# A change to a kernel

A Trainium2 kernel in raw Bass. Each change is traced through the code before it is run; then its result is given, and at the end why.

## The inputs

From the reference program:

~~~python
kernel_name = 'mk_vit_tower_d1_tok_img512_r4_0ab9c4'
~~~

The reference program's inputs, by name, type and shape:

~~~text
x: float32 [128, 3, 224, 224]
L0_tok_W: float32 [128, 2352]
L0_tok_b: float32 [128]
L0_tok_class_token: float32 [1, 128]
L0_tok_pos_embed: float32 [65, 128]
L0_attn_W_c: float32 [256, 128]
L0_ffn_ln_in_g: float32 [128]
L0_ffn_ln_in_b: float32 [128]
L0_ffn_router_w: float32 [128, 16]
L0_ffn_router_b: float32 [16]
L0_ffn_ew1: float32 [16, 128, 512]
L0_ffn_eb1: float32 [16, 512]
L0_ffn_ew2: float32 [16, 512, 128]
L0_ffn_eb2: float32 [16, 128]
L0_ffn_sw1: float32 [128, 256]
L0_ffn_sb1: float32 [256]
L0_ffn_sw2: float32 [256, 128]
L0_ffn_sb2: float32 [128]
L0_ffn_ff_ln_g: float32 [128]
L0_ffn_ff_ln_b: float32 [128]
L0_ffn_ff_w1: float32 [128, 512]
L0_ffn_ff_b1: float32 [512]
L0_ffn_ff_w2: float32 [512, 128]
L0_ffn_ff_b2: float32 [128]
~~~

## The kernel

This version passes the check below. Parts that the changes do not touch are left out, as marked.

~~~python
from contextlib import ExitStack
import numpy as np
import concourse.bass as bass
from concourse import mybir
F32 = mybir.dt.float32
F32R = mybir.dt.float32r
BF16 = mybir.dt.bfloat16
U32 = mybir.dt.uint32
I32 = mybir.dt.int32
ALU = mybir.AluOpType
ACT = mybir.ActivationFunctionType
AX = mybir.AxisListType
P = 128
D = 128
BATCH, CH, IMG, PATCH = 128, 3, 224, 28
NP = IMG // PATCH
SEQ = NP * NP
KROWS = CH * PATCH
PATCH_TILES = BATCH * SEQ // P
TILES = PATCH_TILES + 1
GT = 4
GTOK = GT * P
GIMG = GTOK // SEQ
GROUPS = PATCH_TILES // GT
TOKENS = TILES * P
E, DH, DS = 16, 512, 256
EC, SC = DH // P, DS // P
TOPK = 2
TEMP = 0.7
SHARED = 0.25
EPS = 1e-5
EROWS = 256
EH = EROWS // P
CAP = -(-TOKENS // EROWS) * EROWS + EROWS
EXPERT_TILES = (TOKENS * TOPK + E * (EROWS - 1)) // EROWS
SPARE_TILES = EXPERT_TILES - TOKENS * TOPK // EROWS
ZROWS = E * CAP + SPARE_TILES * EROWS
MAIN = 21
BLOCKS = ((0, 32), (32, 64), (64, KROWS))
EXTRA = PATCH - MAIN
W_TILES = -(-MAIN // 4)
FOURTH = 96
assert MAIN == len(BLOCKS) * EXTRA and MAIN % 4 == 1
QUADS = MAIN // 4
UNITS = QUADS + 1
HALVES = 2
HTOK, HIMG = GTOK // HALVES, GIMG // HALVES
N_LOADS = 18
C_ID, C_MASK, C_CLS, C_KEEP, C_IOTA, C_PREF, C_BASE, C_TILE = 0, 128, 192, 193, 194, 210, 338, 354
C_END = C_TILE + 1
# ... lines 51 to 55 left out
V_LG, V_LB, V_FG, V_FB, V_TB = V_FB2 + 1, V_FB2 + 2, V_FB2 + 3, V_FB2 + 4, V_FB2 + 5
V_END = V_TB + 1
# ... lines 58 to 70 left out
def build(nc, consts, x, tok_w, tok_b, cls_tok, pos, w_c, ln_g, ln_b, r_w, r_b, ew1, eb1, ew2, eb2,
          sw1, sb1, sw2, sb2, f_g, f_b, fw1, fb1, fw2, fb2, out):
    with ExitStack() as ctx:
        def sb(name, shape, dt=F32):
            return ctx.enter_context(nc.sbuf_tensor(name, shape, dt))
        def sem(name):
            return ctx.enter_context(nc.semaphore(name))
        def dram(name, shape, dt=F32):
            return nc.dram_tensor(name, shape, dt, kind="Internal").ap()
# ... lines 80 to 89 left out
        neghalf = sb("neghalf", [P, 2 * GT])
# ... lines 91 to 103 left out
        XCOLS = GIMG * NP * IMG
        XZ = XCOLS // 4
        region = sb("region", [P, 2 * XCOLS])
        xb = [region[:, u * XCOLS:(u + 1) * XCOLS] for u in range(2)]
        wnat = region[:, XCOLS:XCOLS + CH * PATCH * PATCH].rearrange("h (c y x) -> h c y x", c=CH, y=PATCH)
        wlaid = region[:, XCOLS + CH * PATCH * PATCH:XCOLS + CH * PATCH * PATCH + P * MAIN]\
            .rearrange("h (r s) -> h r s", s=MAIN)
        carved = [0]
        def carve(n):
            carved[0] += n
            assert carved[0] <= 2 * XCOLS
            return region[:, carved[0] - n:carved[0]]
        W = EC * P
# ... lines 117 to 147 left out
        def tm(name):
            return sb(name, [P, GT, D])
# ... lines 150 to 159 left out
        a_bd = tm("a_bd")
# ... lines 161 to 194 left out
        nt = sb("nt", [P, E])
# ... lines 196 to 204 left out
        tail = sb("tail", [1, E], I32)
        zeros = sb("zeros", [P, EH * D])
        zsrc = zeros[:, :].rearrange("p (h d) -> p h d", h=EH)
        bank = [ctx.enter_context(nc.psum_tensor(f"bank{i}", [P, 512], F32)) for i in range(8)]
        def tiles_of(b, w=D):
            return bank[b][:, 0:GT * w].rearrange("p (t d) -> p t d", t=GT)
        pa = bank[0]
        t1, t2, s_ps, t3 = tiles_of(2), bank[3], tiles_of(1), bank[5]
        c_ps, w_ps, t4, t5 = bank[2], bank[3], tiles_of(4), bank[5]
        l_ps = bank[6][:, 0:GT * E].rearrange("p (t e) -> p t e", t=GT)
        p_ps = bank[7][:, 0:(GT + 1) * E].rearrange("p (t e) -> p t e", t=GT + 1)
        w_laid, pads_zeroed = sem("w_laid"), sem("pads_zeroed")
        ld_id, ld_const, ld_w = sem("ld_id"), sem("ld_const"), sem("ld_w")
        memset_done, dve_setup = sem("memset_done"), sem("dve_setup")
        cls_var, cls_rstd, xcls_ready = sem("cls_var"), sem("cls_rstd"), sem("xcls_ready")
        setup_t, wp_t = sem("setup_t"), sem("wp_t")
        cols_ready, xclsT_ready = sem("cols_ready"), sem("xclsT_ready")
        xact_ready, block_moved, xunit_used = sem("xact_ready"), sem("block_moved"), sem("xunit_used")
        gap_zeroed = [sem(f"gap_zeroed{u}") for u in range(2)]
        wp_ready = sem("wp_ready")
        x_loaded = [[sem(f"x_loaded{k}{u}") for u in range(HALVES)] for k in range(2)]
        hF_ready, t1_done, h_ready = sem("hF_ready"), sem("t1_done"), sem("h_ready")
        var1_ready, rstd1_ready, xh_ready, vp_ready = sem("var1_ready"), sem("rstd1_ready"), sem("xh_ready"), sem("vp_ready")
        t2_done, xT_ready, s_done, smax_ready = sem("t2_done"), sem("xT_ready"), sem("s_done"), sem("smax_ready")
        e_ready, a_ready, t3_done, aT_ready = sem("e_ready"), sem("a_ready"), sem("t3_done"), sem("aT_ready")
# ... lines 230 to 262 left out
        A_STEPS, R_STEPS = 7, 16
        FF_BANK = (0, 5, 1, 2)
        DVE_STEPS, DVE_STEPS3 = A_STEPS + R_STEPS, 3
        def bc(ap, shape):
            return ap.to_broadcast(shape)
        def groups(eng, first, last, body):
            assert (last - first) % 2 == 0
            with eng.Fori(0, (last - first) // 2) as i:
                for j in range(first, first + 2):
                    body(i * 2 + j, j % 2, i + j // 2)
        def one(body, g):
            body(g, g % 2, g // 2)
        def plain(eng):
            eng.sem_inc(wait_carried, 1)
        def col(n):
            return cols[:, n:n + 1]
        def half(k, u):
            return xb[k].rearrange("p (u t x) -> p u t x", u=HALVES, x=PATCH)[:, u]
        def block_parts(k, u, n):
            lo, hi = BLOCKS[n]
            buf = half(k, u)
            return buf[FOURTH:FOURTH + hi - lo, :, n * EXTRA:(n + 1) * EXTRA], buf[lo:hi, :, MAIN:PATCH]
        def units_before(g, u):
            return g * (HALVES * UNITS) + u * UNITS
        def zero_tails(eng, first):
            eng.wait_ge(tail_ready, 1)
            with eng.Fori(0, E // 8) as e:
                rows = [eng.value_load(tail[0:1, bass.ds(e * 4 + (first + n), 1)], min_val=0, max_val=ZROWS - EROWS)
                        for n in range(4)]
                for row in rows:
                    eng.dma_start(z_rows[bass.ds(row, EROWS)].rearrange("(h p) d -> p h d", p=P), zsrc)\
                       .then_inc(tails_zeroed, 16)
        block = ctx.enter_context(nc.Block())
        @block.sync
        def _(sp):
            def load_x(g, k, u):
                for b in range(u * HIMG, (u + 1) * HIMG):
                    dst = xb[k][0:KROWS].rearrange("p (b n w) -> p b n w", b=GIMG, n=NP)[:, b]
                    for c in range(CH):
                        src = x[bass.ds(g * GIMG + b, 1), c].rearrange("o (n y) w -> y (o n) w", y=PATCH)
                        sp.dma_start(dst[c:KROWS:CH], src).then_inc(x_loaded[k][u], 16)
            def reload_x(g, k, u):
                sp.wait_ge(xact_ready, units_before(g - 2, u + 1))
                load_x(g, k, u)
            def stores(r, k, h, nt=GT):
                tile = r * GT - GT if nt == GT else PATCH_TILES
                sp.wait_ge(hT_ready, r + 1)
                sp.dma_start(ht_dram[:, bass.ds(tile, nt)],
                             hT[:, 0:nt * P].rearrange("p (t c) -> p t c", t=nt)).then_inc(hT_free, 16)
                sp.wait_ge(r_ready, r + 1)
                sp.dma_start(r_dram[:, bass.ds(tile, nt)], rr[:, 0:nt]).then_inc(r_free, 16)
            sp.dma_start(cst[:, :], consts).then_inc(ld_id, 16)
            sp.dma_start(wnat, tok_w.rearrange("h (c y x) -> h c y x", c=CH, y=PATCH)).then_inc(ld_w, 16)
            def zero_gaps(k):
                for lo, hi in ((KROWS, FOURTH), (FOURTH + BLOCKS[-1][1] - BLOCKS[-1][0], P)):
                    n = zeros.shape[1]
                    dst = xb[k][lo:hi].rearrange("p (r c) -> p r c", c=n)
                    sp.dma_start(dst, zeros[lo:hi, :].unsqueeze(1).to_broadcast([hi - lo, XCOLS // n, n])).then_inc(gap_zeroed[k], 16)
            load_x(0, 0, 0)
            load_x(0, 0, 1)
            sp.wait_ge(memset_done, 2)
            zero_gaps(0)
            sp.wait_ge(wp_t, W_TILES)
            zero_gaps(1)
            load_x(1, 1, 0)
            load_x(1, 1, 1)
            for s in range(2, SPARE_TILES):
                at = E * CAP + s * EROWS
                sp.dma_start(z_rows[at:at + EROWS].rearrange("(h p) d -> p h d", p=P), zsrc).then_inc(spare_zeroed, 16)
            def step(g, k, h, nt=GT):
                reload_x(g + 2, k, 0)
                stores(g - 1, 1 - k, h - 1 + k, nt)
                reload_x(g + 2, k, 1)
# ... lines 336 to 344 left out
            def expert_weights(j, n):
                ex = sp.value_load(ejc[0:1, bass.ds(j, 1)], min_val=0, max_val=E - 1)
                sp.wait_ge(w1l_ready, j - 3) if n >= 4 else None
                sp.dma_start(w1b[n % 4], ew1[bass.ds(ex, 1)].rearrange("o d h -> d (o h)")).then_inc(w1_loaded[n % 4], 16)
                sp.wait_ge(down_done, j - 3) if n >= 4 else None
                sp.dma_start(w2b[n % 4], ew2[bass.ds(ex, 1)].rearrange("o (c p) d -> p (o c) d", p=P))\
                  .then_inc(w2_loaded[n % 4], 16)
            def first_row(j):
                return sp.value_load(rowj[0:1, bass.ds(j, 1)], min_val=0, max_val=ZROWS - EROWS)
            def expert_rows(j, n, row=None):
                row = first_row(j) if row is None else row
                sp.wait_ge(tin_done, j - 3) if n >= 4 else None
                sp.dma_start(zin[n % 4], z_rows[bass.ds(row, EROWS)].rearrange("(h p) d -> p h d", p=P))\
                  .then_inc(zin_loaded[n % 4], 16)
            def expert_loads(j, n):
                expert_rows(j, n)
                expert_weights(j, n)
# ... lines 362 to 376 left out
            for dst, src in ((sw1_t, sw1), (sw2_t, sw2.rearrange("(c p) d -> p c d", p=P)), (fw1_t, fw1),
                             (fw2_t, fw2.rearrange("(c p) d -> p c d", p=P))):
                sp.dma_start(dst, src).then_inc(w3_loaded, 16)
            for q in range(2):
                sp.dma_start(ht3[q], ht_dram[:, q * GT:(q + 1) * GT].rearrange("p t c -> p (t c)")).then_inc(ht_loaded[q], 16)
# ... lines 382 to 390 left out
            def load_ht(q, k, n, nt=GT):
                sp.wait_ge(u_done, n)
                sp.dma_start(ht3[k][:, 0:nt * P].rearrange("p (t c) -> p t c", t=nt),
                             ht_dram[:, bass.ds(q * GT, nt)]).then_inc(ht_loaded[k], 16)
            def store_out(q, nt=GT):
                sp.wait_ge(out_ready, q + 2)
                res = r_res.rearrange("p (t d) -> p t d", d=D)
                for t in range(nt):
                    if nt == GT:
                        dst = out[bass.ds(q * GIMG + 2 * t, 2), 1:SEQ + 1]
                    else:
                        dst = out[:, 0]
                    sp.dma_start(dst, res[:, bass.ds(q * GT + t, 1)].rearrange("p o d -> p (o d)"))\
                      .then_inc(out_stored, 16)
            def step3(q, k, h):
                store_out(q)
                load_ht(q + 5, (k + 5) % 2, q * 6 + 12)
# ... lines 408 to 418 left out
        def _(act):
# ... lines 420 to 430 left out
            for dst, src in loads:
                act.dma_start(dst, src).then_inc(ld_const, 16)
            act.wait_ge(ld_w, 16)
            act.wait_ge(pads_zeroed, 1)
            for c in range(1, CH):
                act.activation(wlaid[:, c:KROWS:CH], wnat[:, c, :, 0:MAIN], ACT.Copy).then_inc(w_laid, 1)
            for b in range(W_TILES):
                n = min(4, MAIN - 4 * b)
                act.wait_ge(wp_t, b + 1)
                act.activation(wp[:, 4 * b:4 * b + n].rearrange("p x h -> p (x h)"), bank[b][:, 0:n * P], ACT.Copy)\
                   .then_inc(wp_ready, 1)
# ... lines 442 to 446 left out
            act.wait_ge(cols_ready, 1)
            def copy_units(g, k, lo, hi):
                for n in range(lo, hi):
                    u, i = divmod(n, UNITS)
                    for j in range(len(BLOCKS)):
                        if 4 * i <= j * EXTRA < 4 * i + 4:
                            act.wait_ge(block_moved, g * (HALVES * len(BLOCKS)) + (u * len(BLOCKS) + j + 1))
                    if n >= UNITS or not (isinstance(g, int) and g == 0):
                        act.wait_ge(xunit_used, units_before(g, u - 1) + (i + 1))
# ... lines 456 to 462 left out
            def take_patch(g):
                act.wait_ge(xunit_used, units_before(g, HALVES))
                act.activation(hF[:, :], pa[:, :], ACT.Identity, bias=col(V_TB)).then_inc(hF_ready, 1)
            def take_x(g):
                act.wait_ge(t2_done, g + 1)
                act.activation(xT, t2[:, :], ACT.Copy)
                act.activation(xs[:, :, 0:SEQ - 1], t2[:, :].rearrange("p (i s) -> p i s", s=SEQ)[:, :, 0:SEQ - 1],
                               ACT.Copy).then_inc(xT_ready, 1)
            def take_z(g, k, h, nt=GT):
                if not (isinstance(g, int) and g == 0):
                    act.wait_ge(hT_free, g * 16)
                act.wait_ge(t5_done, g + 1)
                act.activation(hT[:, 0:nt * P], t5[:, 0:nt * P], ACT.Identity, scale=col(V_LG), bias=col(V_LB))\
                   .then_inc(hT_ready, 1)
            def take_r(g, k, h, nt=GT):
                if not (isinstance(g, int) and g == 0):
                    act.wait_ge(r_free, g * 16)
                act.wait_ge(rs_ready, g + 1)
                for t in range(nt):
                    ins = act.activation(rr[:, t], h2[:, t], ACT.Identity, scale=rs1[:, t:t + 1], bias=rs2[:, t:t + 1])
                ins.then_inc(r_ready, 1)
            def take_s(g):
                act.wait_ge(smax_ready, g + 1)
                act.activation(s_t[:, :, :], s_t[:, :, :], ACT.Exp).then_inc(e_ready, 1)
            def route_b(g, nt=GT):
                act.wait_ge(gate_ready, g + 1)
                act.activation(d18[:, 0:nt], d18[:, 0:nt], ACT.Exp, scale=1.0 / TEMP).then_inc(gexp_ready, 1)
            def take_a(g):
                act.wait_ge(t3_done, g + 1)
                act.activation(aT[:, :], t3[:, :], ACT.Copy).then_inc(aT_ready, 1)
            def take_c(g):
                act.wait_ge(c_done, g + 1)
                act.activation(cT[:, :], c_ps[:, :], ACT.Copy).then_inc(cT_ready, 1)
            def take_w(g, nt=GT):
                act.wait_ge(w_done, g + 1)
                act.activation(th[:, 0:nt * P], w_ps[:, 0:nt * P], ACT.Tanh, scale=0.5).then_inc(th_ready, 1)
            def body(g, k, h, ahead=2, nt=GT):
                def high(lo, hi):
                    if ahead:
                        copy_units(g + 1, 1 - k, lo, hi)
                def high_next(lo, hi):
                    if ahead > 1:
                        copy_units(g + 2, k, lo, hi)
                high(4, 5)
                take_x(g)
                high(5, 7)
                take_s(g)
                high(7, 9)
                take_a(g)
                high(9, 10)
                take_c(g)
                take_z(g, k, h, nt)
                high(10, 12)
                take_r(g, k, h, nt)
                route_b(g, nt)
                if ahead:
                    take_patch(g + 1)
                high_next(0, 1)
                take_w(g + 1)
                high_next(1, 4)
# ... lines 523 to 536 left out
            def take_in(j, n):
                act.wait_ge(h2l_ready, j - 1) if n > 1 else None
                act.wait_ge(tin_done, j + 1)
                act.activation(h2T[n % 2], bank[0][:, 0:EROWS], ACT.Identity, scale=col(V_LG), bias=col(V_LB))\
                   .then_inc(h2T_ready, 1)
            def silus(j, n, ahead=True):
                ex = act.value_load(ejc[0:1, bass.ds(j, 1)], min_val=0, max_val=E - 1)
                bias = [cols[:, bass.ds(ex * EC + c, 1)] for c in range(EC)]
                for c in range(EC):
                    if c == 2 and ahead:
                        take_in(j + 1, n + 1)
                    act.wait_ge(up_done, j * EC + c + 1)
                    act.activation(ehT[n % 2][:, c], bank[1 + c][:, 0:EROWS], ACT.Silu, bias=bias[c])\
                       .then_inc(eh_ready, 1)
            act.wait_ge(tab_ready, 1)
            act.wait_ge(memset_done, 2)
            act.activation(spare[:, :], neghalf[:, 0:1], ACT.Silu)
            take_in(0, 0)
            for j in range(4):
                silus(j, j)
            with act.Fori(1, EXPERT_TILES // 4 - 1) as i:
                act.activation(spare[:, :], neghalf[:, 0:1], ACT.Silu)
                for n in range(4):
                    silus(i * 4 + n, 4 + n)
            for j in range(EXPERT_TILES - 4, EXPERT_TILES):
                silus(j, j, ahead=j + 1 < EXPERT_TILES)
            def silu3(n, b, dst, bias, w):
                act.wait_ge(u_done, n + 1)
                act.activation(dst[:, 0:w], bank[b][:, 0:w], ACT.Silu, bias=bias).then_inc(u_used, 1)
            def sh_silu(q, n, nt=GT):
                for c in range(SC):
                    silu3(n + c, (4 + c) % 3, shs[:, c], col(V_SB1 + c), nt * P)
            def sh_out(q, nt=GT):
                act.wait_ge(shd_done, q + 1)
                act.activation(shF[:, 0:nt * P], bank[3][:, 0:nt * P], ACT.Identity, scale=SHARED, bias=sb2q[:, 0:1])\
                   .then_inc(shF_ready, 1)
            def z_in(q, nt=GT):
                act.wait_ge(tz_done, q + 1)
                act.activation(h4T[:, 0:nt * P], bank[5][:, 0:nt * P], ACT.Identity, scale=col(V_FG), bias=col(V_FB))
                act.activation(h4h[:, 0:nt * P], bank[5][:, 0:nt * P], ACT.Identity, scale=col(V_FG), bias=col(V_FB))\
                   .then_inc(h4T_ready, 1)
            def ff_silu(q, n, nt=GT):
                for c in range(EC):
                    silu3(n + c, FF_BANK[c], ffs[:, c], col(V_FB1 + c), nt * P)
            def ff_out(q, nt=GT):
                act.wait_ge(ffd_done, q + 1)
                act.activation(oF[:, 0:nt * P], bank[4][:, 0:nt * P], ACT.Identity, bias=col(V_FB2)).then_inc(oF_ready, 1)
            def ht_high(q, k, h, nt=GT):
                act.wait_ge(ht_loaded[k], h * 16 + 16)
                act.activation(hth[:, 0:nt * P], ht3[k][:, 0:nt * P], ACT.Copy).then_inc(hth_ready, 1)
# ... lines 587 to 593 left out
            def step3(q, k, h, sh3=GT, sh2=GT, z1=GT, now=GT, n=None):
                n = q * 6 + 6 if n is None else n
                if sh3:
                    ht_high(q + 3, 1 - k, h + (k + 3) // 2, sh3)
                ff_silu(q, n, now)
                if sh2:
                    sh_out(q + 2, sh2)
                if z1:
                    z_in(q + 1, z1)
                ff_out(q, now)
                if sh3:
                    sh_silu(q + 3, n + 4, sh3)
# ... lines 606 to 608 left out
            last = (GROUPS - 3) * 6 + 12
            step3(GROUPS - 2, 0, GROUPS // 2 - 1, sh3=0, sh2=1, n=last)
            step3(GROUPS - 1, 1, GROUPS // 2 - 1, sh3=0, sh2=0, z1=1, n=last + EC)
            step3(GROUPS, 0, GROUPS // 2, sh3=0, sh2=0, z1=0, now=1, n=last + 2 * EC)
        @block.gpsimd
        def _(pool):
            pool.memset(neghalf[:, :], -0.5).then_inc(memset_done, 1)
            def rstd(var_ready, n, dst, var, ready):
                pool.wait_ge(var_ready, n)
                pool.tensor_tensor(dst, var, neghalf[:, 0:var.shape[1]], ALU.pow).then_inc(ready, 1)
            pool.wait_ge(memset_done, 2)
            for u in range(2):
                at = E * CAP + u * EROWS
                pool.dma_start(z_rows[at:at + EROWS].rearrange("(h p) d -> p h d", p=P), zsrc).then_inc(z_free[u], 16)
            rstd(cls_var, 1, rstd1[:, 0:1], var1[:, 0:1], cls_rstd)
            def scatter(r, k, nt=GT):
                pool.wait_ge(z_ready, r + 1)
                pool.wait_ge(pos_ready, r + 1)
                plain(pool)
                for t in range(nt):
                    for s in range(TOPK):
                        n = t * TOPK + s
                        pool.indirect_dma_start(z_rows, bass.IndirectOffsetOnAxis(posg[k][:, n:n + 1], 0),
                                                z[k][:, t], None).then_inc(z_free[k], 16)
            def norms(g):
                rstd(var1_ready, g + 1, rstd1[:, :], var1[:, :], rstd1_ready)
                rstd(var2_ready, g + 1, rstd2[:, :], var2[:, :], rstd2_ready)
            def step(g, k, h):
                norms(g)
                scatter(g - 1, 1 - k)
# ... lines 639 to 644 left out
            scatter(GROUPS, 0)
            pool.wait_ge(past_ready, 1)
            pool.tensor_tensor(past, past, bc(dsh[:, :].unsqueeze(1), [P, TILES * TOPK, E]), ALU.mult)\
                .then_inc(shift_ready, 1)
            def store_y(j, n):
                pool.wait_ge(yout_ready, j + 1)
                plain(pool)
                pool.dma_start(y_rows[bass.ds(j * EROWS, EROWS)].rearrange("(h p) d -> p h d", p=P), yout[n % 2])\
                    .then_inc(y_free[n % 2], 16)
# ... lines 654 to 658 left out
            for k in range(2):
                pool.wait_ge(y_free[k], 16 * (EXPERT_TILES // 2))
            def gather(q, k, s, nt=GT, lo=0):
                if lo == 0:
                    if s == 0:
                        pool.wait_ge(idx_ready, q + 1)
                    if not (isinstance(q, int) and q < 2):
                        pool.wait_ge((mix0_done, mix_done)[s], q - 1)
                    plain(pool)
                for t in range(lo, nt):
# ... lines 669 to 671 left out
            def norms3(q):
                rstd(var4_ready, q + 1, rstd1[:, :], var1[:, :], rstd4_ready)
            def step3(q, k, h, b=GT, a=GT):
                if b:
                    gather(q + 2, k, 1, min(b, GT // 2))
                norms3(q + 1)
                if b == GT:
                    gather(q + 2, k, 1, b, GT // 2)
                if a:
                    gather(q + 3, 1 - k, 0, a)
# ... lines 682 to 687 left out
            step3(0, 0, 0)
            groups(pool, 1, GROUPS - 3, step3)
            step3(GROUPS - 3, 1, GROUPS // 2 - 2, a=1)
            step3(GROUPS - 2, 0, GROUPS // 2 - 1, b=1, a=0)
            step3(GROUPS - 1, 1, GROUPS // 2 - 1, b=0, a=0)
        @block.vector
        def _(dve):
            dve.memset(ones[:, :], 1.0)
            dve.memset(a_bd[:, :, :], 0.0)
            dve.memset(zeros[:, :], 0.0)
            dve.memset(one_e[:, :], 1.0)
            for buf in (var1, var2):
                dve.memset(buf[:, :], 1.0)
            dve.memset(rstd2[:, :], 1.0).then_inc(memset_done, 1)
            dve.memset(wlaid, 0.0).then_inc(pads_zeroed, 1)
            dve.wait_ge(pads_zeroed, 1)
            dve.wait_ge(ld_w, 16)
            dve.tensor_copy(wlaid[:, 0:KROWS:CH], wnat[:, 0, :, 0:MAIN]).then_inc(w_laid, 1)
            for j, (lo, hi) in enumerate(BLOCKS):
                for c in range(CH):
                    first = lo + (c - lo) % CH
                    rows = len(range(first, hi, CH))
                    y = (first - c) // CH
                    at = FOURTH + first - lo
                    dve.tensor_copy(wlaid[:, at:at + CH * (rows - 1) + 1:CH, j * EXTRA:(j + 1) * EXTRA],
                                    wnat[:, c, y:y + rows, MAIN:PATCH]).then_inc(w_laid, 1)
            dve.wait_ge(ld_id, 16)
            dve.wait_ge(ld_const, 16 * N_LOADS)
            n = [0]
            def link(ins):
                n[0] += 1
                ins.then_inc(dve_setup, 1)
            def settle():
                dve.wait_ge(dve_setup, n[0])
            link(dve.tensor_copy(pref[:, :], cst[:, C_PREF:C_PREF + P]))
            link(dve.tensor_copy(base[:, :], cst[:, C_BASE:C_BASE + E]))
# ... lines 724 to 737 left out
            settle()
            def stats(src, nt, st, mv, link, settle):
                for t in range(nt):
                    ins = dve.bn_stats(st[:, t], src(t))
                settle(link(ins))
                plain(dve)
                for t in range(nt):
                    ins = dve.bn_aggr(mv[:, t], st[:, t])
                settle(link(ins))
            def normalise(dst, src, mv, scale, nt):
                for t in range(nt):
                    ins = dve.tensor_scalar(dst[:, t], src[:, t], mv[:, t, 0:1], scale[:, t:t + 1],
                                            ALU.subtract, ALU.mult)
                return ins
            mask3 = bc(mask.unsqueeze(1), [P, GT, SEQ])
            def attend_norm(g, k, link, settle):
                dve.wait_ge(h_ready, g + 1)
                stats(lambda t: h[k][:, t], GT, st, mv, link, settle)
                dve.tensor_scalar(var1[:, :], mv[:, :, 1], EPS, None, ALU.add).then_inc(var1_ready, 1)
            def move_block(g, k, h, u, n):
                if n == 0:
                    if isinstance(g, int) and g < 2 and u == 0:
                        dve.wait_ge(gap_zeroed[g], 32)
                    dve.wait_ge(x_loaded[k][u], h * (16 * HIMG * CH) + 16 * HIMG * CH)
                dst, src = block_parts(k, u, n)
                dve.tensor_copy(dst, src).then_inc(block_moved, 1)
            def body(r, k, h_, nt=GT, attn=True, ahead=2):
                m = [0]
                nk = nt * TOPK
                slot = r * nk - nk if nt == GT else PATCH_TILES * TOPK
                def link(ins):
                    m[0] += 1
                    ins.then_inc(dve_step, 1)
                    return m[0]
                def settle(n):
                    dve.wait_ge(dve_step, r * DVE_STEPS + n)
                def move(n):
                    if ahead:
                        move_block(r + 1, 1 - k, h_ + k, 1, n)
                def move_next(n):
                    if ahead > 1:
                        move_block(r + 2, k, h_ + 1, 0, n)
# ... lines 780 to 865 left out
                w_out = w_all[:, bass.ds(slot, nk)].rearrange("p (t k) -> p t k", k=TOPK)
                dve.tensor_tensor(w_out, d18[:, 0:nt, E:E + TOPK], bc(rgsm[:, 0:nt].unsqueeze(2), [P, nt, TOPK]), ALU.mult)
                settle(pp_step)
                settle(link(dve.tensor_reduce(posf[:, 0:nk], pk, AX.X, ALU.add)))
                dve.tensor_copy(pos_all[:, bass.ds(slot, nk)], posf[:, 0:nk])
                dve.tensor_copy(posg[k][:, 0:nk], posf[:, 0:nk]).then_inc(pos_ready, 1)
                assert m[0] == A_STEPS * attn + R_STEPS, m[0]
            for g, u in ((0, 0), (0, 1), (1, 0)):
                for j in range(len(BLOCKS)):
                    move_block(g, g, 0, u, j)
            body(0, 0, 0, nt=1)
            groups(dve, 1, GROUPS - 3, body)
            one(body, GROUPS - 3)
            body(GROUPS - 2, 0, GROUPS // 2 - 1, ahead=1)
# ... lines 880 to 884 left out
            def tlink(ins):
                n[0] += 1
                ins.then_inc(tab_step, 1)
                dve.wait_ge(tab_step, n[0])
# ... lines 889 to 910 left out
            def rows_out(j, n, h_):
                ex = dve.value_load(ejc[0:1, bass.ds(j, 1)], min_val=0, max_val=E - 1)
                bias = eb2_rows[:, bass.ds(ex * D, D)]
                if n > 1:
                    dve.wait_ge(y_free[n % 2], h_ * 16)
                dve.wait_ge(down_done, j + 1)
                dve.tensor_tensor(yout[n % 2], bank[5 + n % 2][:, 0:EROWS].rearrange("p (h d) -> p h d", h=EH),
                                  bc(bias.unsqueeze(1), [P, EH, D]), ALU.add).then_inc(yout_ready, 1)
            def split_w1(j, n, h):
                dve.wait_ge(up_done, j * EC - EC) if n > 1 else None
                dve.wait_ge(w1_loaded[n % 4], h * 16 + 16)
                dve.tensor_copy(w1h[n % 2], w1b[n % 4]).then_inc(w1h_ready, 1)
                dve.wait_ge(w1h_ready, j + 1)
                dve.tensor_tensor(w1l[n % 2], w1b[n % 4], w1h[n % 2], ALU.subtract).then_inc(w1l_ready, 1)
            def split_rows(j, n):
                dve.wait_ge(up_done, j * EC - EC) if n > 1 else None
                dve.wait_ge(h2T_ready, j + 1)
                dve.tensor_copy(h2h[n % 2], h2T[n % 2]).then_inc(h2h_ready, 1)
                dve.wait_ge(h2h_ready, j + 1)
                dve.tensor_tensor(h2l[n % 2], h2T[n % 2], h2h[n % 2], ALU.subtract).then_inc(h2l_ready, 1)
            def step2(j, n, q=0):
                static = isinstance(j, int)
                if not static or j + 1 < EXPERT_TILES:
                    split_rows(j + 1, n + 1)
                if not static or j + 2 < EXPERT_TILES:
                    split_w1(j + 2, n + 2, q + (n + 2) // 4)
                if n >= 1 and not (static and j > EXPERT_TILES):
                    rows_out(j - 1, n - 1, q * 2 + (n - 1) // 2)
# ... lines 939 to 948 left out
            for w, high, low in ((fw1_t, fw1h, fw1l), (sw1_t, sw1h, sw1l)):
                tlink(dve.tensor_copy(high, w))
                dve.tensor_tensor(low, w, high, ALU.subtract).then_inc(fw_parts, 1)
            with dve.Fori(1, EXPERT_TILES // 4 - 1) as i:
                for n in range(4):
# ... lines 954 to 956 left out
            def copy_idx(q, k, nt=GT):
                dve.tensor_copy(gidx[k][:, 0:nt * TOPK], pos_all[:, bass.ds(q * (GT * TOPK), nt * TOPK)]).then_inc(idx_ready, 1)
            tsh = tiles_of(6)
            def add_rows(q, k, s, nt, done):
                for t in range(nt):
                    w = w_all[:, bass.ds(q * (GT * TOPK) + (t * TOPK + s), 1)]
                    ins = dve.scalar_tensor_tensor(out=moe[:, t], in0=gat[k][:, t, s], scalar=w,
                                                   in1=tsh[:, t] if s == 0 else moe[:, t], op0=ALU.mult, op1=ALU.add)
                ins.then_inc(done, 1)
            def mix0(q, k, h_, nt=GT):
                dve.wait_ge(gathered[0][k], h_ * (16 * GT) + 16 * nt)
                dve.wait_ge(tsh_done, q + 1)
                if not (isinstance(q, int) and q == 0):
                    dve.wait_ge(z4_ready, q)
                add_rows(q, k, 0, nt, mix0_done)
            def step_of(q, at):
                dve.wait_ge(dve_step3, q * DVE_STEPS3 + at)
            def mix1(q, k, h_, nt=GT):
                dve.wait_ge(gathered[1][k], h_ * (16 * GT) + 16 * nt)
                dve.wait_ge(mix0_done, q + 1)
                add_rows(q, k, 1, nt, mix_done)
            def mix_stats(q, nt=GT):
                dve.wait_ge(mix_done, q + 1)
                for t in range(nt):
                    ins = dve.bn_stats(st[:, t], moe[:, t])
                ins.then_inc(dve_step3, 1)
# ... lines 983 to 992 left out
            def h4_low(q, nt=GT):
                dve.wait_ge(h4T_ready, q + 1)
                dve.tensor_tensor(h4l[:, 0:nt * P], h4T[:, 0:nt * P], h4h[:, 0:nt * P], ALU.subtract).then_inc(h4l_ready, 1)
            def z_out(q, nt=GT):
                dve.wait_ge(rstd4_ready, q + 1)
                if not (isinstance(q, int) and q == 0):
                    dve.wait_ge(tz_done, q)
                normalise(z4, moe, mv, rstd1, nt).then_inc(z4_ready, 1)
                step_of(q, 3)
            def out3(q, nt=GT):
                dve.wait_ge(tout3_done, q + 1)
                res = r_res[:, bass.ds(q * GTOK, nt * D)].rearrange("p (t d) -> p t d", t=nt)
                dve.tensor_tensor(res, tiles_of(7)[:, 0:nt], res, ALU.add).then_inc(out_ready, 1)
            def ht_low(q, k, nt=GT):
                dve.wait_ge(hth_ready, q + 1)
                dve.tensor_tensor(htl[:, 0:nt * P], ht3[k][:, 0:nt * P], hth[:, 0:nt * P], ALU.subtract).then_inc(htl_ready, 1)
            def step3(q, k, h_, out=GT, m1=GT, m2=GT, m3=GT, sh3=GT):
                if m1:
                    norm(q + 1, m1)
                if out:
                    out3(q - 1, out)
                if m3:
                    copy_idx(q + 3, 1 - k, m3)
                if m1:
                    z_out(q + 1, m1)
                if sh3:
                    ht_low(q + 3, 1 - k, sh3)
                if m2:
                    mix0(q + 2, k, h_ + 1, m2)
                    mix1(q + 2, k, h_ + 1, m2)
                if m1:
                    h4_low(q + 1, m1)
                if m2:
                    mix_stats(q + 2, m2)
# ... lines 1027 to 1047 left out
            step3(GROUPS - 1, 1, GROUPS // 2 - 1, m1=1, m2=0, m3=0, sh3=0)
            step3(GROUPS, 0, GROUPS // 2, m1=0, m2=0, m3=0, sh3=0)
            out3(GROUPS, 1)
        @block.tensor
        def _(pe):
            pe.wait_ge(ld_id, 16)
            pe.wait_ge(memset_done, 2)
            pe.wait_ge(w_laid, CH + CH * len(BLOCKS))
            for s in range(MAIN):
                ins = pe.transpose(bank[s // 4][:, (s % 4) * P:(s % 4 + 1) * P], wlaid[:, :, s], ident)
                if s % 4 == 3 or s == MAIN - 1:
                    ins.then_inc(wp_t, 1)
            WARM = 3
            def patch(g, lo, hi):
                for n in range(lo, hi):
                    u, i = divmod(n, UNITS)
                    pe.wait_ge(xact_ready, units_before(g, u) + (i + 1))
                    out_cols = pa[:, u * HTOK:(u + 1) * HTOK]
                    for s in range(4 * i, min(4 * i + 4, MAIN)):
                        cols_in = xquad[i][:, s % 4 // 2, :, s % 2] if i < QUADS else xlast[:, :]
                        ins = pe.matmul(out_cols, wp[:, s], cols_in, start=s == 0, stop=s == MAIN - 1)
                    ins.then_inc(xunit_used, 1)
            def transposes(dst, src, nt, done):
                for t in range(nt):
                    ins = pe.transpose(dst(t), src(t), ident)
                ins.then_inc(done, 1)
            def scores(g):
                pe.wait_ge(xT_ready, g + 1)
                for t in range(GT):
                    ins = pe.matmul(s_ps[:, t], xT[:, t * P:(t + 1) * P],
                                    xs[:, 2 * t:2 * t + 2].rearrange("p i s -> p (i s)"), start=True, stop=True)
                ins.then_inc(s_done, 1)
            def context(g):
                pe.wait_ge(vp_ready, g + 1)
                pe.wait_ge(aT_ready, g + 1)
                for t in range(GT):
                    ins = pe.matmul(c_ps[:, t * P:(t + 1) * P], vp[:, t], aT[:, t * P:(t + 1) * P], start=True, stop=True)
                ins.then_inc(c_done, 1)
            def t_th(g, nt=GT):
                pe.wait_ge(th_ready, g + 1)
                transposes(lambda t: t4[:, t], lambda t: th[:, t * P:(t + 1) * P], nt, t4_done)
            def t_zz(g, k, nt=GT):
                pe.wait_ge(z_ready, g + 1)
                transposes(lambda t: t5[:, t * P:(t + 1) * P], lambda t: z[k][:, t], nt, t5_done)
            def gates(g, k, nt=GT):
                pe.wait_ge(hT_ready, g + 1)
                for t in range(nt):
                    ins = pe.matmul(l_ps[:, t], hT[:, t * P:(t + 1) * P], rw[:, :], start=True, stop=True)
                ins.then_inc(l_done, 1)
            def ranks(g, nt=GT):
                pe.wait_ge(m2_ready, g + 1)
                pe.matmul(p_ps[:, 0:nt], pref[:, :], m2[:, 0:nt], start=True, stop=False)
                ins = pe.matmul(p_ps[:, nt], ones[:, :], m2[:, nt - 1], start=False, stop=nt == 1)
                for s in range(nt - 1):
                    if s == 0:
                        pe.matmul(p_ps[:, 1:nt], ones[:, :], m2[:, 0:nt - 1], start=False, stop=False)
                    else:
                        pe.matmul(p_ps[:, 1 + s:nt + 1], ones[:, :], m2[:, 0:nt - s], start=False, stop=False)
                if nt > 1:
                    ins = pe.matmul(p_ps[:, nt], ones[:, :], m2[:, 0], start=False, stop=True)
                ins.then_inc(p_done, 1)
            def body(g, k, h, ahead=True, nt=GT):
                def patches(lo, hi):
                    if ahead:
                        patch(g + 1, lo, hi)
                pe.wait_ge(hF_ready, g + 1)
                transposes(lambda t: t1[:, t], lambda t: hF[:, t * P:(t + 1) * P], GT, t1_done)
                patches(0, 1)
                t_th(g, nt)
                patches(1, 3)
                pe.wait_ge(xh_ready, g + 1)
                transposes(lambda t: t2[:, t * P:(t + 1) * P], lambda t: xh[:, t], GT, t2_done)
                patches(3, 4)
                scores(g)
                patches(4, 8)
                pe.wait_ge(a_ready, g + 1)
                transposes(lambda t: t3[:, t * P:(t + 1) * P], lambda t: a_bd[:, t], GT, t3_done)
                patches(8, 9)
                context(g)
                t_zz(g, k, nt)
                patches(9, 10)
                gates(g, k, nt)
                patches(10, 12)
                pe.matmul(w_ps[:, :], wc[:, 1], xT[:, :], start=True, stop=False)
                ranks(g, nt)
                pe.wait_ge(cT_ready, g + 1)
                pe.matmul(w_ps[:, :], wc[:, 0], cT[:, :], start=False, stop=True).then_inc(w_done, 1)
            pe.wait_ge(ld_const, 16 * N_LOADS)
            pe.transpose(bank[7][:, 0:V_END], vecs, ident[0:V_END, 0:V_END]).then_inc(setup_t, 1)
            pe.wait_ge(cols_ready, 1)
            pe.wait_ge(xcls_ready, 1)
            pe.transpose(bank[7][:, P:2 * P], xcls, ident).then_inc(setup_t, 1)
            pe.wait_ge(xclsT_ready, 1)
            pe.wait_ge(wp_ready, W_TILES)
            pe.matmul(w_ps[:, 0:P], wc[:, 1], xclsT, start=True, stop=True).then_inc(w_done, 1)
            for _ in range(WARM):
                pe.matmul(bank[1][:, :], a_bd[:, 0], a_bd[:, :].rearrange("p t d -> p (t d)"), start=True, stop=True)
            patch(0, 0, HALVES * UNITS)
            body(0, 0, 0, nt=1)
            groups(pe, 1, GROUPS - 1, body)
            body(GROUPS - 1, 1, GROUPS // 2 - 1, ahead=False)
            t_th(GROUPS)
            t_zz(GROUPS, 0)
            gates(GROUPS, 0)
            ranks(GROUPS)
            pe.wait_ge(ejt_ready, 1)
            for c in range(2):
                ins = pe.transpose(bank[6][0:1, c * P:(c + 1) * P], ejt[:, c:c + 1], ident)
            ins.then_inc(tej_done, 1)
            def t_in(j, n, h):
                pe.wait_ge(zin_loaded[n % 4], h * 16 + 16)
                if n > 0:
                    pe.wait_ge(h2T_ready, j)
                for i in range(EH):
                    ins = pe.transpose(bank[0][:, i * P:(i + 1) * P], zin[n % 4][:, i], ident)
                ins.then_inc(tin_done, 1)
# ... lines 1164 to 1184 left out
            def step2(j, n, h, first=0):
                if not (isinstance(j, int) and j + 1 >= EXPERT_TILES):
                    t_in(j + 1, n + 1, h + (n % 4 + 1) // 4)
                if not (isinstance(j, int) and j >= EXPERT_TILES):
                    up(j, n, h)
                if n - 1 >= first and not (isinstance(j, int) and j > EXPERT_TILES):
                    down(j - 1, n - 1, h - (n % 4 == 0))
# ... lines 1192 to 1197 left out
            for j in range(EXPERT_TILES - 4, EXPERT_TILES + 1):
                step2(j, j, j // 4)
            def in_parts(dst, c, terms, nt):
                for i, (w, v) in enumerate(terms):
                    ins = pe.matmul(dst, w[:, c * P:(c + 1) * P], v[:, 0:nt * P], start=i == 0, stop=i == len(terms) - 1)
                ins.then_inc(u_done, 1)
            def sh_up(q, n, nt=GT):
                pe.wait_ge(htl_ready, q + 1)
                for c in range(SC):
                    if not (isinstance(n, int) and n + c < 3):
                        pe.wait_ge(u_used, n + c - 2)
                    in_parts(bank[(4 + c) % 3][:, 0:nt * P], c, ((sw1h, hth), (sw1h, htl), (sw1l, hth)), nt)
            def sh_down(q, n, nt=GT):
                pe.wait_ge(u_used, n)
                for c in range(SC):
                    ins = pe.matmul(bank[3][:, 0:nt * P], sw2_t[:, c], shs[:, c, 0:nt * P], start=c == 0, stop=c == SC - 1)
                ins.then_inc(shd_done, 1)
            def t_sh(q, nt=GT):
                pe.wait_ge(shF_ready, q + 1)
                transposes(lambda t: bank[6][:, t * P:(t + 1) * P], lambda t: shF[:, t * P:(t + 1) * P], nt, tsh_done)
            def t_z(q, nt=GT):
                pe.wait_ge(z4_ready, q + 1)
                transposes(lambda t: bank[5][:, t * P:(t + 1) * P], lambda t: z4[:, t], nt, tz_done)
            def ff_up(q, n, nt=GT):
                pe.wait_ge(h4l_ready, q + 1)
                for c in range(EC):
                    if c > 1:
                        pe.wait_ge(u_used, n + (c - 3))
                    in_parts(bank[FF_BANK[c]][:, 0:nt * P], c, ((fw1h, h4h), (fw1h, h4l), (fw1l, h4h)), nt)
# ... lines 1227 to 1236 left out
            def t_out3(q, nt=GT):
                pe.wait_ge(oF_ready, q + 1)
                pe.wait_ge(out_ready, q + 1)
                transposes(lambda t: bank[7][:, t * P:(t + 1) * P], lambda t: oF[:, t * P:(t + 1) * P], nt, tout3_done)
# ... lines 1241 to 1252 left out
            def step3(q, k, h, sh3=GT, sh2=GT, z1=GT, now=GT, n=None):
                n = q * 6 + 6 if n is None else n
                ff_up(q, n, now)
                if sh2:
                    sh_down(q + 2, n, sh2)
                ff_down(q, n, now, sh2, z1)
                if sh3:
                    sh_up(q + 3, n + 4, sh3)
                t_out3(q, now)
# ... lines 1262 to 1268 left out
_INS = ["x", "L0_tok_W", "L0_tok_b", "L0_tok_class_token", "L0_tok_pos_embed", "L0_attn_W_c", "L0_ffn_ln_in_g",
# ... lines 1270 to 1272 left out
def kernel(**inputs):
# ... lines 1274 to 1281 left out
    for name, a in arrays.items():
        args.append(nc.dram_tensor(name, a.shape, _mybir.dt.from_np(a.dtype), kind="ExternalInput").ap())
    out = nc.dram_tensor("out_0", (BATCH, SEQ + 1, D), _mybir.dt.float32, kind="ExternalOutput").ap()
# ... lines 1285 to 1288 left out
~~~

## The check

Each version is built for the chip and then run in the instruction-level simulator with its race detector on. The run must end, and the outputs must be finite and agree with the reference within bounds. A version can fail by a data race, a semaphore race, a deadlock, NaN or inf, wrong values, a read of memory that it has not written, or a refusal by the build. The simulator fills memory that was never written with NaN and refuses most reads of bytes that still belong to an earlier tile. The race detector takes semaphore waits and drains, with what follows from them, as order. Queue order serves between TensorE's matmuls and transposes, except in the row-tile case below; on another engine it does not order a compute instruction's write after an earlier compute instruction's read, whatever the distance. It also counts as data races, when nothing orders them, two engines on one PSUM bank and 32-partition quadrant, reads included; two matmuls from different row tiles of one tiling mode into one bank and quadrant; and two Pool instructions in which different Q7 cores both read or both write the same 16 partitions, the cores being counted from each operand's start partition. A wait on an engine's compute instruction covers its earlier compute instructions. Most reads of SBUF or PSUM bytes last written under another tensor's name are refused, padding included.

## Change 1, to the kernel above

~~~diff
--- before.py
+++ after.py
@@ -40,6 +40,8 @@
 EXTRA = PATCH - MAIN
 W_TILES = -(-MAIN // 4)
 FOURTH = 96
+DVE_GAPS = [(0, 0), (0, 2), (0, 4), (1, 4), (1, 6), (1, 0), (1, 2)]
+POOL_GAPS = [(0, 1), (0, 3), (0, 5), (0, 6), (0, 7), (1, 3), (1, 5), (1, 7), (1, 1)]
 assert MAIN == len(BLOCKS) * EXTRA and MAIN % 4 == 1
 QUADS = MAIN // 4
 UNITS = QUADS + 1
@@ -215,12 +217,12 @@
         p_ps = bank[7][:, 0:(GT + 1) * E].rearrange("p (t e) -> p t e", t=GT + 1)
         w_laid, pads_zeroed = sem("w_laid"), sem("pads_zeroed")
         ld_id, ld_const, ld_w = sem("ld_id"), sem("ld_const"), sem("ld_w")
-        memset_done, dve_setup = sem("memset_done"), sem("dve_setup")
+        memset_done, neghalf_set, dve_setup = sem("memset_done"), sem("neghalf_set"), sem("dve_setup")
         cls_var, cls_rstd, xcls_ready = sem("cls_var"), sem("cls_rstd"), sem("xcls_ready")
         setup_t, wp_t = sem("setup_t"), sem("wp_t")
         cols_ready, xclsT_ready = sem("cols_ready"), sem("xclsT_ready")
         xact_ready, block_moved, xunit_used = sem("xact_ready"), sem("block_moved"), sem("xunit_used")
-        gap_zeroed = [sem(f"gap_zeroed{u}") for u in range(2)]
+        gap_zeroed_dve, gap_zeroed_pool = sem("gap_zeroed_dve"), sem("gap_zeroed_pool")
         wp_ready = sem("wp_ready")
         x_loaded = [[sem(f"x_loaded{k}{u}") for u in range(HALVES)] for k in range(2)]
         hF_ready, t1_done, h_ready = sem("hF_ready"), sem("t1_done"), sem("h_ready")
@@ -281,7 +283,11 @@
         def block_parts(k, u, n):
             lo, hi = BLOCKS[n]
             buf = half(k, u)
-            return buf[FOURTH:FOURTH + hi - lo, :, n * EXTRA:(n + 1) * EXTRA], buf[lo:hi, :, MAIN:PATCH]
+            hi = lo + P - FOURTH
+            return buf[FOURTH:P, :, n * EXTRA:(n + 1) * EXTRA], buf[lo:hi, :, MAIN:PATCH]
+        def zero_gap(eng, g, b, done):
+            w = XCOLS // GIMG
+            eng.memset(xb[g][2 * 32:FOURTH, b * w:(b + 1) * w], 0.0).then_inc(done, 1)
         def units_before(g, u):
             return g * (HALVES * UNITS) + u * UNITS
         def zero_tails(eng, first):
@@ -297,6 +303,10 @@
         def _(sp):
             def load_x(g, k, u):
                 for b in range(u * HIMG, (u + 1) * HIMG):
+                    if isinstance(g, int) and g < 2:
+                        for eng_zeroed, order in ((gap_zeroed_dve, DVE_GAPS), (gap_zeroed_pool, POOL_GAPS)):
+                            if (g, b) in order:
+                                sp.wait_ge(eng_zeroed, order.index((g, b)) + 1)
                     dst = xb[k][0:KROWS].rearrange("p (b n w) -> p b n w", b=GIMG, n=NP)[:, b]
                     for c in range(CH):
                         src = x[bass.ds(g * GIMG + b, 1), c].rearrange("o (n y) w -> y (o n) w", y=PATCH)
@@ -313,19 +323,11 @@
                 sp.dma_start(r_dram[:, bass.ds(tile, nt)], rr[:, 0:nt]).then_inc(r_free, 16)
             sp.dma_start(cst[:, :], consts).then_inc(ld_id, 16)
             sp.dma_start(wnat, tok_w.rearrange("h (c y x) -> h c y x", c=CH, y=PATCH)).then_inc(ld_w, 16)
-            def zero_gaps(k):
-                for lo, hi in ((KROWS, FOURTH), (FOURTH + BLOCKS[-1][1] - BLOCKS[-1][0], P)):
-                    n = zeros.shape[1]
-                    dst = xb[k][lo:hi].rearrange("p (r c) -> p r c", c=n)
-                    sp.dma_start(dst, zeros[lo:hi, :].unsqueeze(1).to_broadcast([hi - lo, XCOLS // n, n])).then_inc(gap_zeroed[k], 16)
             load_x(0, 0, 0)
             load_x(0, 0, 1)
-            sp.wait_ge(memset_done, 2)
-            zero_gaps(0)
-            sp.wait_ge(wp_t, W_TILES)
-            zero_gaps(1)
             load_x(1, 1, 0)
             load_x(1, 1, 1)
+            sp.wait_ge(memset_done, 1)
             for s in range(2, SPARE_TILES):
                 at = E * CAP + s * EROWS
                 sp.dma_start(z_rows[at:at + EROWS].rearrange("(h p) d -> p h d", p=P), zsrc).then_inc(spare_zeroed, 16)
@@ -511,8 +513,8 @@
                 take_a(g)
                 high(9, 10)
                 take_c(g)
+                high(10, 12)
                 take_z(g, k, h, nt)
-                high(10, 12)
                 take_r(g, k, h, nt)
                 route_b(g, nt)
                 if ahead:
@@ -549,7 +551,8 @@
                     act.activation(ehT[n % 2][:, c], bank[1 + c][:, 0:EROWS], ACT.Silu, bias=bias[c])\
                        .then_inc(eh_ready, 1)
             act.wait_ge(tab_ready, 1)
-            act.wait_ge(memset_done, 2)
+            act.wait_ge(memset_done, 1)
+            act.wait_ge(neghalf_set, 1)
             act.activation(spare[:, :], neghalf[:, 0:1], ACT.Silu)
             take_in(0, 0)
             for j in range(4):
@@ -612,11 +615,17 @@
             step3(GROUPS, 0, GROUPS // 2, sh3=0, sh2=0, z1=0, now=1, n=last + 2 * EC)
         @block.gpsimd
         def _(pool):
-            pool.memset(neghalf[:, :], -0.5).then_inc(memset_done, 1)
+            pool.memset(neghalf[:, :], -0.5).then_inc(neghalf_set, 1)
+            pool.wait_ge(neghalf_set, 1)
+            for n in range(8):
+                zero_gap(pool, *POOL_GAPS[n], gap_zeroed_pool)
+            pool.wait_ge(wp_t, W_TILES)
+            zero_gap(pool, *POOL_GAPS[8], gap_zeroed_pool)
+            pool.wait_ge(gap_zeroed_pool, len(POOL_GAPS))
             def rstd(var_ready, n, dst, var, ready):
                 pool.wait_ge(var_ready, n)
                 pool.tensor_tensor(dst, var, neghalf[:, 0:var.shape[1]], ALU.pow).then_inc(ready, 1)
-            pool.wait_ge(memset_done, 2)
+            pool.wait_ge(memset_done, 1)
             for u in range(2):
                 at = E * CAP + u * EROWS
                 pool.dma_start(z_rows[at:at + EROWS].rearrange("(h p) d -> p h d", p=P), zsrc).then_inc(z_free[u], 16)
@@ -692,6 +701,14 @@
             step3(GROUPS - 1, 1, GROUPS // 2 - 1, b=0, a=0)
         @block.vector
         def _(dve):
+            def move_block(g, k, h, u, n):
+                if n == 0:
+                    dve.wait_ge(x_loaded[k][u], h * (16 * HIMG * CH) + 16 * HIMG * CH)
+                dst, src = block_parts(k, u, n)
+                dve.tensor_copy(dst, src).then_inc(block_moved, 1)
+            for n in range(3):
+                zero_gap(dve, *DVE_GAPS[n], gap_zeroed_dve)
+            dve.memset(wlaid, 0.0).then_inc(pads_zeroed, 1)
             dve.memset(ones[:, :], 1.0)
             dve.memset(a_bd[:, :, :], 0.0)
             dve.memset(zeros[:, :], 0.0)
@@ -699,7 +716,6 @@
             for buf in (var1, var2):
                 dve.memset(buf[:, :], 1.0)
             dve.memset(rstd2[:, :], 1.0).then_inc(memset_done, 1)
-            dve.memset(wlaid, 0.0).then_inc(pads_zeroed, 1)
             dve.wait_ge(pads_zeroed, 1)
             dve.wait_ge(ld_w, 16)
             dve.tensor_copy(wlaid[:, 0:KROWS:CH], wnat[:, 0, :, 0:MAIN]).then_inc(w_laid, 1)
@@ -711,6 +727,14 @@
                     at = FOURTH + first - lo
                     dve.tensor_copy(wlaid[:, at:at + CH * (rows - 1) + 1:CH, j * EXTRA:(j + 1) * EXTRA],
                                     wnat[:, c, y:y + rows, MAIN:PATCH]).then_inc(w_laid, 1)
+            zero_gap(dve, *DVE_GAPS[3], gap_zeroed_dve)
+            zero_gap(dve, *DVE_GAPS[4], gap_zeroed_dve)
+            dve.wait_ge(w_laid, CH + CH * len(BLOCKS))
+            zero_gap(dve, *DVE_GAPS[5], gap_zeroed_dve)
+            for j in range(len(BLOCKS)):
+                move_block(0, 0, 0, 0, j)
+            dve.wait_ge(wp_t, W_TILES)
+            zero_gap(dve, *DVE_GAPS[6], gap_zeroed_dve)
             dve.wait_ge(ld_id, 16)
             dve.wait_ge(ld_const, 16 * N_LOADS)
             n = [0]
@@ -754,13 +778,6 @@
                 dve.wait_ge(h_ready, g + 1)
                 stats(lambda t: h[k][:, t], GT, st, mv, link, settle)
                 dve.tensor_scalar(var1[:, :], mv[:, :, 1], EPS, None, ALU.add).then_inc(var1_ready, 1)
-            def move_block(g, k, h, u, n):
-                if n == 0:
-                    if isinstance(g, int) and g < 2 and u == 0:
-                        dve.wait_ge(gap_zeroed[g], 32)
-                    dve.wait_ge(x_loaded[k][u], h * (16 * HIMG * CH) + 16 * HIMG * CH)
-                dst, src = block_parts(k, u, n)
-                dve.tensor_copy(dst, src).then_inc(block_moved, 1)
             def body(r, k, h_, nt=GT, attn=True, ahead=2):
                 m = [0]
                 nk = nt * TOPK
@@ -870,7 +887,7 @@
                 dve.tensor_copy(pos_all[:, bass.ds(slot, nk)], posf[:, 0:nk])
                 dve.tensor_copy(posg[k][:, 0:nk], posf[:, 0:nk]).then_inc(pos_ready, 1)
                 assert m[0] == A_STEPS * attn + R_STEPS, m[0]
-            for g, u in ((0, 0), (0, 1), (1, 0)):
+            for g, u in ((0, 1), (1, 0)):
                 for j in range(len(BLOCKS)):
                     move_block(g, g, 0, u, j)
             body(0, 0, 0, nt=1)
@@ -1051,13 +1068,12 @@
         @block.tensor
         def _(pe):
             pe.wait_ge(ld_id, 16)
-            pe.wait_ge(memset_done, 2)
+            pe.wait_ge(memset_done, 1)
             pe.wait_ge(w_laid, CH + CH * len(BLOCKS))
             for s in range(MAIN):
                 ins = pe.transpose(bank[s // 4][:, (s % 4) * P:(s % 4 + 1) * P], wlaid[:, :, s], ident)
                 if s % 4 == 3 or s == MAIN - 1:
                     ins.then_inc(wp_t, 1)
-            WARM = 3
             def patch(g, lo, hi):
                 for n in range(lo, hi):
                     u, i = divmod(n, UNITS)
@@ -1128,8 +1144,8 @@
                 patches(9, 10)
                 gates(g, k, nt)
                 patches(10, 12)
+                ranks(g, nt)
                 pe.matmul(w_ps[:, :], wc[:, 1], xT[:, :], start=True, stop=False)
-                ranks(g, nt)
                 pe.wait_ge(cT_ready, g + 1)
                 pe.matmul(w_ps[:, :], wc[:, 0], cT[:, :], start=False, stop=True).then_inc(w_done, 1)
             pe.wait_ge(ld_const, 16 * N_LOADS)
@@ -1140,8 +1156,6 @@
             pe.wait_ge(xclsT_ready, 1)
             pe.wait_ge(wp_ready, W_TILES)
             pe.matmul(w_ps[:, 0:P], wc[:, 1], xclsT, start=True, stop=True).then_inc(w_done, 1)
-            for _ in range(WARM):
-                pe.matmul(bank[1][:, :], a_bd[:, 0], a_bd[:, :].rearrange("p t d -> p (t d)"), start=True, stop=True)
             patch(0, 0, HALVES * UNITS)
             body(0, 0, 0, nt=1)
             groups(pe, 1, GROUPS - 1, body)
~~~

### Trace

1. The hunks, in order.
 - Constants `DVE_GAPS` (7 pairs) and `POOL_GAPS` (9 pairs).
 - Semaphores: `neghalf_set` is new. `gap_zeroed_dve` and `gap_zeroed_pool` replace `gap_zeroed[2]`.
 - `block_parts` always spans 32 rows. `zero_gap` memsets rows 64:96 of one image.
 - SP: `load_x` gets waits; `zero_gaps` and its waits are removed; the `memset_done` wait moves later with value 1.
 - ACT: `high(10, 12)` moves before `take_z`; waits change near `spare`.
 - Pool: nine memsets and their waits.
 - DVE: `move_block` moves up, seven memsets are added, the `wlaid` memset comes earlier, and group 0 half 0 is moved during setup.
 - PE: `memset_done` value 1, the `WARM` matmuls on bank 1 are removed, and `ranks` (bank 7) precedes the first `w_ps` matmul (bank 3).

2. Sizes. GIMG = 8, XCOLS = 8*8*224 = 14336, and one image is 1792 columns. Inside `xb[1]`, `wnat` holds 0..2352 and `wlaid` holds 2352..5040. Image 0 (0..1792) touches only `wnat`, image 1 touches both, image 2 (3584..5376) touches `wlaid`, and image 3 starts at 5376, clear of both. The lists hold 16 distinct pairs, which is 2 groups times 8 images.

3. Can a gap memset destroy weights?
 - (1,3), (1,5), (1,7), (1,4) and (1,6) lie at or above 5376.
 - (1,0) follows `dve.wait_ge(w_laid, CH + CH * len(BLOCKS))`, value 12. The increments are 2 from ACT, 1 + 9 from DVE. All `wnat` readers are therefore finished, DVE's own included, and `ld_w` was waited before them.
 - (1,2) on DVE and (1,1) on Pool follow `wait_ge(wp_t, W_TILES)`, value 6. PE posts that after s = 3, 7, 11, 15, 19, 20, and itself waited for `w_laid` 12. Both tensors are dead by then.

4. Can an x DMA race a memset on rows 64..83, or the weights?
 - For group 0, images 0..7 wait dve 1, pool 1, dve 2, pool 2, dve 3, pool 3, pool 4, pool 5.
 - For group 1 they wait dve 6, pool 9, dve 7, pool 6, dve 4, pool 7, dve 5, pool 8.
 - Each count is the pair's position plus 1, and each semaphore has one incrementing engine.
 - Group 1 image 0 starts after dve 6, hence after `w_laid` 12. Images 1 and 2 start after `wp_t` 6. The removed SP wait on `wp_t` is thus replaced where the bytes need it.
 - Reloads begin at g = 2, write rows 0:84 only, and skip the new waits.

5. Does the wider `block_parts` read unwritten rows? For n = 2 the source is rows 64:96, columns 21..27 of each patch. Rows 64..83 come from the DMA and 84..95 from the memset. DVE waits `x_loaded[k][u]` >= 192 (4 images, 3 channels, 16 each). Those DMAs were issued after SP had waited on both zeroing engines, so Pool's memsets are ordered before DVE's read. Rows 84..95 are never rewritten, so later groups find zero there.

6. Rows 116..127 were zeroed by DMA before; who writes them now? Blocks 0 and 1 are 32 rows, filling 96..127 at columns 0..13. Block 2 fills 96..127 at columns 14..20, with zeros at 116..127. Columns 21..27 of rows 116..127 stay unwritten in `xb[0]`. Rows 96..115 at those columns were already written by nothing in the passing version, and the copies serve s < 21, so a full-height read there would already have been refused as a read of unwritten memory. `copy_units` is partly left out. Its printed waits demand block 1 at unit 1 (7 in 4..7) and block 2 at unit 3 (14 in 12..15), so each column is written before it is copied. The matching weight rows are zeros from the `wlaid` memset.

7. Could a later move overwrite rows ACT still reads? The move waits for `x_loaded`. The reload waited `xact_ready` for all units of that half, and ACT's last copies there come after all three blocks. The extra 12 rows follow the same chain.

8. Pool cores. The `neghalf` memset starts at partition 0, a gap memset at 64, so the checker counts different cores for partitions 64..95. `pool.wait_ge(neghalf_set, 1)` orders the first gap after `neghalf`. The nine gaps share start 64 and hence the same cores. `pool.wait_ge(gap_zeroed_pool, len(POOL_GAPS))` orders the later start-0 instructions. The Trainium skill's GPSIMD page asks for exactly such a completion wait. SBUF memsets of 32 partitions from 64 stay in one quadrant on both engines.

9. Setup deadlock?
 - DVE posts dve 1..3, `pads_zeroed` and `memset_done` with no wait in front. Pool posts pool 1..8 needing only its own `neghalf`.
 - SP issued `ld_w` before any gap wait, so DVE and ACT reach `w_laid` 12. PE then needs `ld_id` and `memset_done` 1 and posts `wp_t` 6.
 - DVE's early `move_block(0, 0, 0, 0, j)` needs group 0 half 0, whose loads need dve 2 and pool 2, all posted earlier.
 - SP stops at group 1 image 0 for dve 6, posted before that move, then for pool 9 and dve 7, which need `wp_t` and, for dve 7, that move. No cycle appears.

10. `memset_done` now reaches 1. The printed waits on SP, ACT, Pool and PE all ask for 1. ACT and Pool wait separately for `neghalf_set` before reading `neghalf`. The hidden setup lines cannot be judged. SP's `zsrc` users still follow the `memset_done` wait, so `zeros` is written. `block_moved` keeps order (0,0), (0,1), (1,0), three each.

11. ACT reorder. Unit 10 waits `xunit_used` >= (g+1)*12 + 5 and unit 11 >= (g+1)*12 + 6. PE posts both in `patches(4, 8)`, ahead of `context` and `t_zz`. Neither unit adds a block wait (16 <= 14 and 20 <= 14 are false). ACT passes, then meets `t5_done` as before. PE's `gates` waits on `hT_ready`, which no longer precedes the copies; nothing those copies wait for lies behind `gates`.

12. PE reorder. `ranks` already stood before the second `w_ps` matmul and `w_done`, so its wait on `m2_ready` gains no dependence. The start matmul on bank 3 still follows `xT_ready` (through `scores`), which ends ACT's read of t2. A consumer of `p_done` no longer has that matmul covered. The printed next writer of `xT`, `take_x(g + 1)`, waits `t2_done`, posted later on PE, and matmuls complete in program order. The `w_ps` reader waits `w_done`.

13. `WARM` removed. `scores` writes all four 128-column tiles of bank 1 with `start=True`, so no bytes or bits from the warm-up were needed. The `wp_ready` wait before `patch` remains.

14. Forecast. No fault was found in the printed lines. The riskiest new access is DVE's read of rows 84..95 that Pool zeroed, with no direct Pool wait. It is closed by `sp.wait_ge(eng_zeroed, order.index((g, b)) + 1)` followed by DVE's `x_loaded` wait. The version is expected to pass, the remainder resting on left-out setup lines.

Verdict before the run: it passes the check (chance of passing: 88 in 100).

### Result

The version passed the check. It also gave the right result on a Trainium2 chip.

## Why change 1 passed

A near version failed with a semaphore race:

~~~text
SemaphoreRace: DVE (I-3158) increments semaphore 105:memset_done from 1 to 2 and is not ordered after Pool (I-2725)'s wait for it >= 1, which can be met by Pool (I-2723) (incremented it to 1) and also by this update: on hardware the wait may pass after either.
~~~

From that version to this one:

~~~diff
--- before.py
+++ after.py
@@ -218,5 +218,5 @@
         w_laid, pads_zeroed = sem("w_laid"), sem("pads_zeroed")
         ld_id, ld_const, ld_w = sem("ld_id"), sem("ld_const"), sem("ld_w")
-        memset_done, dve_setup = sem("memset_done"), sem("dve_setup")
+        memset_done, neghalf_set, dve_setup = sem("memset_done"), sem("neghalf_set"), sem("dve_setup")
         cls_var, cls_rstd, xcls_ready = sem("cls_var"), sem("cls_rstd"), sem("xcls_ready")
         setup_t, wp_t = sem("setup_t"), sem("wp_t")
@@ -328,5 +328,5 @@
             load_x(1, 1, 0)
             load_x(1, 1, 1)
-            sp.wait_ge(memset_done, 2)
+            sp.wait_ge(memset_done, 1)
             for s in range(2, SPARE_TILES):
                 at = E * CAP + s * EROWS
@@ -552,5 +552,6 @@
                        .then_inc(eh_ready, 1)
             act.wait_ge(tab_ready, 1)
-            act.wait_ge(memset_done, 2)
+            act.wait_ge(memset_done, 1)
+            act.wait_ge(neghalf_set, 1)
             act.activation(spare[:, :], neghalf[:, 0:1], ACT.Silu)
             take_in(0, 0)
@@ -615,6 +616,6 @@
         @block.gpsimd
         def _(pool):
-            pool.memset(neghalf[:, :], -0.5).then_inc(memset_done, 1)
-            pool.wait_ge(memset_done, 1)
+            pool.memset(neghalf[:, :], -0.5).then_inc(neghalf_set, 1)
+            pool.wait_ge(neghalf_set, 1)
             for n in range(8):
                 zero_gap(pool, *POOL_GAPS[n], gap_zeroed_pool)
@@ -625,5 +626,5 @@
                 pool.wait_ge(var_ready, n)
                 pool.tensor_tensor(dst, var, neghalf[:, 0:var.shape[1]], ALU.pow).then_inc(ready, 1)
-            pool.wait_ge(memset_done, 2)
+            pool.wait_ge(memset_done, 1)
             for u in range(2):
                 at = E * CAP + u * EROWS
@@ -1068,5 +1069,5 @@
         def _(pe):
             pe.wait_ge(ld_id, 16)
-            pe.wait_ge(memset_done, 2)
+            pe.wait_ge(memset_done, 1)
             pe.wait_ge(w_laid, CH + CH * len(BLOCKS))
             for s in range(MAIN):
~~~

The easiest break is the first Pool wait. The starting kernel let Pool's `neghalf` memset and DVE's `rstd2` memset both increment `memset_done`. Every printed wait on it asked for 2, a value that needs both increments, so their order did not matter.

The change adds a Pool wait directly after the `neghalf` memset. The near version wrote that as `pool.wait_ge(memset_done, 1)`. The message says that Pool (I-2723) or DVE (I-3158) can meet this wait, with the DVE update not ordered after Pool (I-2725)'s wait. Value 1 therefore did not prove that `neghalf` was written. This rule comes from the message and the stated check.

Here `pool.memset(neghalf[:, :], -0.5).then_inc(neghalf_set, 1)` and `pool.wait_ge(neghalf_set, 1)` give that wait one possible source. `memset_done` keeps only DVE's increment in the printed lines, so its waits drop to 1. ACT adds `act.wait_ge(neghalf_set, 1)` before reading `neghalf`.

The gap counters follow the same pattern: `gap_zeroed_dve` is incremented only by DVE and `gap_zeroed_pool` only by Pool. SP waits for each pair's position plus 1 before loading that image. The near version was not reported on a chip; this version also gave the right result there.

The trace in hindsight. The forecast was right. Step 10 decided it by separating `neghalf_set` from `memset_done`, and step 4 by noting one incrementing engine per gap semaphore. Step 10 counted the values but never asked what a shared semaphore with a wait for 1 would do, which is the near version's failure.

Step 8 says the GPSIMD page "asks for exactly such a completion wait": that page speaks of a Pool instruction that reads partitions another core wrote, while these are memsets to different buffers. The two-core write rule used there comes from the stated check.

Steps 6 and 10 leaned partly on left-out lines of `copy_units` and the setup. The passing result closes those doubts for the check.

To carry over. When a new intermediate wait is added on a semaphore that two engines increment, check whether the other engine's increment alone can reach the waited value; waits for the full total do not show that a smaller one is safe.
